# A change to a kernel

A Trainium2 kernel in Tile for eight cores. Each change is traced through the code before it is run; then its result is given, and at the end why.

## The inputs

From the reference program:

~~~python
kernel_name = 'mk_hybrid_d1_jaxref_r8_21788d'
~~~

The reference program's inputs, by name, type and shape, before any split over the cores:

~~~text
L0_attn_a_x: bfloat16 [2, 1024, 256]
L0_attn_a_wq: bfloat16 [256, 256]
L0_attn_a_wk: bfloat16 [256, 64]
L0_attn_a_wv: bfloat16 [256, 64]
L0_attn_a_wo: bfloat16 [256, 256]
L0_attn_b_Wq: bfloat16 [256, 256]
L0_attn_b_bq: bfloat16 [256]
L0_attn_b_Wk: bfloat16 [256, 256]
L0_attn_b_bk: bfloat16 [256]
L0_attn_b_Wv: bfloat16 [256, 256]
L0_attn_b_bv: bfloat16 [256]
L0_attn_b_Wo: bfloat16 [256, 256]
L0_attn_b_bo: bfloat16 [256]
L0_ffn_w_gate_up: bfloat16 [2048, 256]
L0_ffn_w_down: bfloat16 [256, 1024]
~~~

## The kernel

This version passes the check below.

~~~python
from itertools import chain
import ml_dtypes
import numpy as np
import concourse.bass as bass
import concourse.tile as tile
from concourse import mybir
BF = mybir.dt.bfloat16
F32 = mybir.dt.float32
F16 = mybir.dt.float16
ACTF = mybir.ActivationFunctionType
ALU = mybir.AluOpType
AX = mybir.AxisListType
NEG = -1.0e30
PARTS = ((0, 192), (192, 256))
NSUB = (2, 1)
BANKS = (((0, 3, 5), (1, 2, 4)), (tuple(range(8)),))
def pieces(part, bank):
    lo, hi = PARTS[part]
    out, off = [], 0
    for j in BANKS[part][bank]:
        q0 = max(lo, 32 * j)
        out.append((j, off, q0 - lo, hi - q0))
        off += hi - q0
    return out, off
def _f16(a):
    return np.ascontiguousarray(a).astype(np.float16)
def _tables():
    freq = 10000.0 ** (-(np.arange(4) * (2.0 / 8)))
    row = np.arange(128) % 32
    d, quad = row // 4, row % 4
    sign = np.where(d % 2 == 0, -1.0, 1.0)
    def tab(pos, is_b):
        ph = pos[None, :] * freq[d // 2][:, None]
        return np.where(is_b[:, None], sign[:, None] * np.sin(ph), np.cos(ph))
    tk = tab(np.arange(1024).astype(np.float64), quad % 2 == 1)
    percore = np.zeros((4, 128, 256))
    mask = np.zeros((4, 128, 288))
    kap = np.arange(128)
    tau = np.arange(128) % 32
    kb = 4 * (kap % 32) + kap // 32
    for i in range(4):
        percore[i] = tab(4.0 * np.arange(256) + i, quad >= 2)
        mask[i, :, 0:128] = np.where(kap[None] <= 4 * tau[:, None] + i, 0, NEG)
        mask[i, :, 128:256] = np.where(kb[None] <= 4 * tau[:, None] + i, 0, NEG)
        mask[i, :, 256:288] = tau[:, None] == np.arange(32)[None]
    return _f16(tk), _f16(percore), mask.astype(ml_dtypes.bfloat16)
def drive(main, side):
    for _ in main:
        next(side, None)
def drain(gen):
    for _ in gen:
        pass
def input_shard_spec():
    return {"L0_attn_a_x": ("core_a", None, None)}
def kernel(tc, ins, outs):
    _Kernel(tc, ins, outs).run()
class _Kernel:
    def __init__(self, tc, ins, outs):
        self.tc, self.nc, self.ins, self.out = tc, tc.nc, ins, outs[0]
    def run(self):
        tc, nc = self.tc, self.nc
        with (
            tc.sbuf_pool(name="const", bufs=1) as cp,
            tc.sbuf_pool(name="work", bufs=2) as wp,
            tc.psum_pool(name="ps", bufs=1) as pp,
            tc.tile_pool(name="dram", bufs=1, space=bass.MemoryType.DRAM) as dp,
            nc.allow_non_contiguous_dma(reason="small bias loads"),
        ):
            self.cp, self.wp, self.pp, self.dp = cp, wp, pp, dp
            self.loads()
            self.acc = pp.tile([128, 2, 256], F32, name="acc", tag="acc", bufs=1)
            self.nacc = 0
            self.pend = []
            self.done = 0
            with tc.manual_schedule(engines={mybir.EngineType.PE, mybir.EngineType.DVE, mybir.EngineType.Activation}):
                self.body()
    def body(self):
        side = chain(self.project_a(), self.tail_a(0), self.tail_a(1))
        next(side)
        drive(self.attention_a(0), side)
        drive(self.attention_a(1), side)
        self.flush()
        while not self.sent[0]:
            next(side)
        drain(self.project_b(0))
        side = chain(side, self.tail_b(0), self.tail_b(1))
        drive(self.attention_b(0), side)
        self.flush()
        while not self.sent[1]:
            next(side)
        drain(self.project_b(1))
        drive(self.attention_b(1), side)
        self.flush()
        drain(side)
    def loads(self):
        nc, cp, ins = self.nc, self.cp, self.ins
        tk_np, pc_np, mk_np = _tables()
        mk_d = nc.inline_tensor(mk_np, "masks")
        tk_d = nc.inline_tensor(tk_np, "rope_k")
        pc_d = nc.inline_tensor(pc_np, "percore")
        id_d = nc.inline_tensor(_f16(np.eye(128)), "ident")
        self.pid = nc.partition_id()
        self.i = i = self.pid % 4
        self.b = self.pid // 4
        x = ins["L0_attn_a_x"]
        self.x_all = cp.tile([128, 8, 256], BF, name="x_all")
        xv = x[0].rearrange("(j p) d -> p j d", p=128)
        self.w3 = cp.tile([128, 2, 384], BF, name="w3")
        self.xT = cp.tile([128, 2, 1024], BF, name="xT")
        self.tk = cp.tile([128, 1024], F16, name="tk")
        self.pc = cp.tile([128, 256], F16, name="pc")
        self.mk = cp.tile([128, 288], BF, name="mk")
        self.ident = cp.tile([128, 128], F16, name="ident")
        nc.sync.dma_start(out=self.x_all[:, 0:4], in_=xv[:, 0:4])
        for k, (n, a, b) in enumerate((("wk", 256, 320), ("wq", 0, 256), ("wv", 320, 384))):
            nc.scalar.dma_start(out=self.w3[:, :, a:b], in_=ins["L0_attn_a_" + n].rearrange("(c p) n -> p c n", p=128))
        nc.sync.dma_start(out=self.x_all[:, 4:8], in_=xv[:, 4:8])
        nc.sync.dma_start_transpose(out=self.xT[:, :, 0:768], in_=x[0, 0:768])
        nc.scalar.dma_start(out=self.ident[:], in_=id_d[:])
        nc.scalar.dma_start(out=self.tk[:], in_=tk_d[:])
        nc.sync.dma_start_transpose(out=self.xT[:, :, 768:1024], in_=x[0, 768:1024])
        nc.gpsimd.dma_start(
            out=self.pc[:], in_=pc_d[bass.ds(i, 1)].rearrange("o p f -> (o p) f")
        )
        nc.gpsimd.dma_start(
            out=self.mk[:], in_=mk_d[bass.ds(i, 1)].rearrange("o p f -> (o p) f")
        )
        self.ones = cp.tile([128, 128], BF, name="ones")
        nc.vector.memset(self.ones[:], 1.0 / 256)
        self.vauga = cp.tile([128, 8, 8, 32], BF, name="vauga")
        nc.vector.memset(self.vauga[:], 1.0)
        self.wox = cp.tile([128, 8, 256], BF, name="wox")
        nc.vector.memset(self.wox[:], 0.0)
        zero = cp.tile([128, 1024], BF, name="zero")
        nc.vector.memset(zero[:], 0.0)
        self.on = [cp.tile([128, 8, 32], F16, name=f"on{k}") for k in range(2)]
        for t in self.on:
            nc.vector.memset(t[:], 0.0)
        self.eps = cp.tile([128, 1], F32, name="eps")
        nc.vector.memset(self.eps[:], 1e-5)
        self.half = cp.tile([128, 2], F32, name="half")
        nc.vector.memset(self.half[:], -0.5)
        self.bqk = cp.tile([128, 2, 4], BF, name="bqk")
        nc.vector.memset(self.bqk[:], 0.0)
        self.identb = cp.tile([128, 128], BF, name="identb")
        nc.gpsimd.tensor_copy(self.identb[:], self.ident[:])
        self.x_own = []
        self.x2 = [None, None]
        self.hG = [None, None]
        self.sent = [False, False]
        self.KTb = cp.tile([128, 4, 1024], F16, name="KTb")
        self.QTb = cp.tile([128, 4, 256], F16, name="QTb")
        self.hB = cp.tile([128, 2, 1024], F16, name="hB")
        self.OTb = cp.tile([128, 4, 256], F16, name="OTb")
        self.vaugb = cp.tile([128, 8, 16, 32], BF, name="vaugb")
        self.rs = cp.tile([128, 8], F32, name="rsx")
        wo = ins["L0_attn_a_wo"].rearrange("(L g s d) n -> L g d s n", L=2, g=4, s=4)
        for L in range(2):
            for g in range(4):
                nc.sync.dma_start(out=self.wox[32 * g : 32 * g + 8, 4 * L : 4 * L + 4], in_=wo[L, g])
        self.wgu = cp.tile([128, 2, 2048], BF, name="wgu")
        nc.sync.dma_start_transpose(out=self.wgu[:], in_=ins["L0_ffn_w_gate_up"][:])
        self.wd = cp.tile([128, 8, 256], BF, name="wd")
        nc.sync.dma_start_transpose(out=self.wd[:], in_=ins["L0_ffn_w_down"][:])
        self.wqb, self.wkb = (cp.tile([128, 2, 512], BF, name=n) for n in ("wqb", "wkb"))
        for w, dst in (("Wq", self.wqb), ("Wk", self.wkb)):
            pad = self.dp.tile([16, 32 * 256], BF, name="pad" + w)
            nc.sync.dma_start(out=pad[:].rearrange("h (c f) -> (h c) f", c=8), in_=zero[:, 0:1024])
            nc.sync.dma_start(
                out=pad[:, 0:4096], in_=ins["L0_attn_b_" + w].rearrange("(h d) n -> h (d n)", d=16)
            )
            nc.sync.dma_start_transpose(out=dst[:], in_=pad[:].rearrange("h (d n) -> (h d) n", n=256))
        self.wvb = cp.tile([128, 2, 256], BF, name="wvb")
        nc.sync.dma_start_transpose(out=self.wvb[:], in_=ins["L0_attn_b_Wv"][:])
        pad = self.dp.tile([256, 512], BF, name="padWo")
        nc.sync.dma_start(out=pad[:].rearrange("(p c) f -> p (c f)", p=128), in_=zero[:, 0:1024])
        nc.sync.dma_start(
            out=pad[:].rearrange("n (h r) -> n h r", r=32)[:, :, 0:16],
            in_=ins["L0_attn_b_Wo"].rearrange("n (h d) -> n h d", d=16),
        )
        self.wob = cp.tile([128, 4, 256], BF, name="wob")
        nc.sync.dma_start_transpose(out=self.wob[:], in_=pad[:])
        for k, n in enumerate(("bq", "bk")):
            bv = ins["L0_attn_b_" + n].rearrange("(t g d) -> g d t", t=4, g=4)
            for g in range(4):
                nc.sync.dma_start(out=self.bqk[32 * g : 32 * g + 16, k], in_=bv[g])
        self.bvo = cp.tile([128, 2, 256], BF, name="bvo")
        nc.sync.dma_start(out=self.bvo[:, 0], in_=ins["L0_attn_b_bv"][:].partition_broadcast(128))
        nc.sync.dma_start(out=self.bvo[:, 1], in_=ins["L0_attn_b_bo"][:].partition_broadcast(128))
    def slot(self, shape, dt=F32, name="s"):
        return self.pp.tile(shape, dt, name=name, tag="s", bufs=3)
    def ln_T(self, src, part, tag, dt, dst):
        nc, wp = self.nc, self.wp
        ns = NSUB[part]
        n = (PARTS[part][1] - PARTS[part][0]) // ns
        st = wp.tile([n, ns, 6], F32, name="st" + tag, bufs=1)
        mv = wp.tile([n, ns, 2], F32, name="mv" + tag, bufs=1)
        rs = wp.tile([n, ns], F32, name="rs" + tag, bufs=1)
        h = wp.tile([n, ns, 256], dt, name="h" + tag, bufs=1)
        for k in range(ns):
            nc.vector.bn_stats(st[:, k], src[:, k])
        for k in range(ns):
            nc.vector.bn_aggr(mv[:, k], st[:, k])
        nc.gpsimd.tensor_scalar(rs[:], mv[:, :, 1], 1e-5, None, ALU.add)
        nc.gpsimd.tensor_tensor(rs[:], rs[:], self.half[0:n, 0:ns], ALU.pow)
        yield
        yield
        for k in range(ns):
            nc.vector.tensor_scalar(
                h[:, k], src[:, k], mv[:, k, 0:1], rs[:, k : k + 1], ALU.subtract, ALU.mult
            )
        yield
        ps = self.slot([128, 2, 1024], dt, "tp")
        for k in range(ns):
            for c in range(2):
                nc.tensor.transpose(
                    ps[:, c, n * k : n * k + n], h[:, k, 128 * c : 128 * c + 128], self.ident[0:n, 0:n]
                )
        yield
        nc.vector.tensor_copy(dst[:], ps[:, :, 0 : n * ns])
    def attend(self, part, T, hd, kt, qt, vaug, kv_of, ot, mask, scale):
        banks = BANKS[part]
        for t in range(T):
            half = self.nacc % 2
            self.nacc += 1
            for b in range(len(banks)):
                p = self.scores(part, t, b, kt, qt, mask, scale)
                self.pend.append((part, t, b, p, half, hd, vaug, kv_of, ot, b == len(banks) - 1))
                yield
                if len(self.pend) > 2:
                    self.pv(*self.pend.pop(0))
                yield
    def flush(self):
        while self.pend:
            self.pv(*self.pend.pop(0))
    def scores(self, part, t, b, kt, qt, mask, scale):
        nc, wp = self.nc, self.wp
        lo, hi = PARTS[part]
        pcs, W = pieces(part, b)
        ps = [self.slot([128, 2, 512]) for _ in range(2)]
        for j, off, q0, w in pcs:
            diag = 32 * j >= lo
            for g in range(4 if diag else 0):
                nc.tensor.matmul(
                    ps[g // 2][:, g % 2, off : off + 32],
                    mask[32 * g : 32 * g + 32],
                    self.mk[32 * g : 32 * g + 32, 256:288],
                    start=True,
                    stop=False,
                    skip_group_check=True,
                )
            for g in range(4):
                nc.tensor.matmul(
                    ps[g // 2][:, g % 2, off : off + w],
                    kt(g, t, j),
                    qt[32 * g : 32 * g + 32, t, lo + q0 : hi],
                    start=not diag,
                    stop=True,
                    skip_group_check=True,
                )
        out = []
        for pair in range(2):
            p = wp.tile([128, 2, W], BF, name="p", tag=f"p{part}", bufs=8)
            nc.scalar.activation(p[:], ps[pair][:, :, 0:W], ACTF.Exp, scale=scale)
            out.append(p)
        return out
    def pv(self, part, t, b, p, half, hd, vaug, kv_of, ot, last):
        nc, wp = self.nc, self.wp
        lo, hi = PARTS[part]
        nq = hi - lo
        acc = self.acc[:, half]
        jl = hi // 32 - 1
        pcs, W = pieces(part, b)
        for j, off, q0, w in pcs:
            for g in range(4):
                nc.tensor.matmul(
                    acc[32 * g : 32 * g + 32, q0:nq],
                    vaug[:, j, kv_of(g, t)],
                    p[g // 2][:, g % 2, off : off + w],
                    start=(j == 0),
                    stop=(j == jl),
                    skip_group_check=True,
                )
        if not last:
            return
        nb = nq // 32
        tr = wp.tile([128, nb, 32], F32, name="tr", tag=f"tr{part}")
        nc.vector.transpose(tr[:].rearrange("p a b -> p (a b)"), acc[:, 0:nq])
        rl = wp.tile([128, nb, 1], F32, name="rl", tag=f"rl{part}")
        nc.vector.reciprocal(rl[:], tr[:, :, hd : hd + 1])
        on = self.on[t % 2]
        nc.vector.tensor_tensor(
            on[:, 0:nb, 0:hd], tr[:, :, 0:hd], rl[:].to_broadcast([128, nb, hd]), ALU.mult
        )
        nc.vector.transpose(ot[:, t, lo:hi], on[:, 0:nb].rearrange("p a b -> p (a b)"))
        self.done += 1
    def out_proj(self, part, T, first, ot, w):
        lo, hi = PARTS[part]
        ns = NSUB[part]
        n = (hi - lo) // ns
        y = None
        for t in range(T):
            while self.done <= first + t:
                yield
            yield
            if y is None:
                y = self.pp.tile([n, ns, 256], F32, name="y", tag="y", bufs=1)
            for a in range(ns):
                self.nc.tensor.matmul(
                    y[:, a],
                    ot[:, t, lo + n * a : lo + n * a + n],
                    w[:, t],
                    start=(t == 0 and a == 0),
                    stop=(t == T - 1),
                    skip_group_check=True,
                )
        return y
    def norm_ffn(self, x, part, dst, tag):
        nc, wp, pp = self.nc, self.wp, self.pp
        ns = NSUB[part]
        nq = PARTS[part][1] - PARTS[part][0]
        n = nq // ns
        hT = wp.tile([128, 2, nq], F16, name="hT" + tag, bufs=1)
        yield from self.ln_T(x, part, tag, F16, hT)
        yield
        hm = wp.tile([128, 8, nq], BF, name="hm" + tag, bufs=1)
        nb = 512 // (2 * nq)
        y = pp.tile([n, ns, 256], F32, name="y", tag="y", bufs=1)
        def down(ms, me):
            for m in range(ms, me):
                for a in range(ns):
                    nc.tensor.matmul(
                        y[:, a],
                        hm[:, m, n * a : n * a + n],
                        self.wd[:, m],
                        start=(m == 0 and a == 0),
                        stop=(m == 7),
                        skip_group_check=True,
                    )
        def gating(ps, sl, m0, th):
            nbk = sl.stop - sl.start
            L = nb * nq
            sg = wp.tile([128, nbk, L], F32, name="sg", tag=f"sg{part}")
            nc.vector.scalar_tensor_tensor(sg[:], th[:], 1.0, ps[:, sl, 0:L], ALU.add, ALU.mult)
            ms = m0 + sl.start * nb
            nc.vector.tensor_tensor(
                hm[:, ms : ms + nbk * nb].rearrange("p (b m) q -> p b (m q)", b=nbk),
                sg[:], ps[:, sl, L : 2 * L], ALU.mult,
            )
            return ms, ms + nbk * nb
        later = []
        for m0 in range(0, 8, 2 * nb):
            ps = self.slot([128, 2, 512], F32, "gu")
            v = ps[:, :, 0 : 2 * nb * nq].rearrange("p b (k m q) -> p b k m q", k=2, m=nb)
            for b in range(2):
                for mm in range(nb):
                    m = m0 + b * nb + mm
                    for k in range(2):
                        for c in range(2):
                            nc.tensor.matmul(
                                v[:, b, k, mm],
                                self.wgu[:, c, 1024 * k + 128 * m : 1024 * k + 128 * m + 128],
                                hT[:, c],
                                start=(c == 0),
                                stop=(c == 1),
                            )
            todo = []
            for sl in [slice(0, 2)] if nb == 1 else [slice(0, 1), slice(1, 2)]:
                th = wp.tile([128, sl.stop - sl.start, nb * nq], F32, name="th", tag=f"th{part}")
                nc.scalar.activation(th[:], ps[:, sl, 0 : nb * nq], ACTF.Tanh, scale=0.5)
                todo.append((ps, sl, m0, th))
            yield
            later += [gating(*q) for q in todo]
            yield
            while len(later) > 1:
                down(*later.pop(0))
        while later:
            down(*later.pop(0))
        yield
        nc.vector.scalar_tensor_tensor(dst[:], y[:], 0.5, x[:], ALU.mult, ALU.add)
    def project_a(self):
        nc, cp, wp = self.nc, self.cp, self.wp
        x = self.ins["L0_attn_a_x"]
        cm = self.slot([128, 384])
        for c in range(2):
            nc.tensor.matmul(cm[:], self.ones[:], self.w3[:, c], start=(c == 0), stop=(c == 1))
        wck = cp.tile([128, 2, 128], F16, name="wck")
        wcq = cp.tile([128, 2, 256], F16, name="wcq")
        def stats(a, b):
            mv = wp.tile([128, b - a, 2], F32, name="mvx", tag=f"mvx{a}", bufs=1)
            st = wp.tile([128, b - a, 6], F32, name="stx", tag=f"stx{a}", bufs=1)
            for j in range(a, b):
                nc.vector.bn_stats(st[:, j - a], self.x_all[:, j])
                nc.vector.bn_aggr(mv[:, j - a], st[:, j - a])
            return mv
        rs = self.rs
        tkr = cp.tile([128, 1024], F16, name="tkr")
        pcr = cp.tile([128, 256], F16, name="pcr")
        xTo = cp.tile([128, 2, 256], BF, name="xTo")
        def rstd(a, b, mv):
            nc.scalar.activation(rs[:, a:b], mv[:, :, 1], ACTF.Sqrt, bias=self.eps[:])
            nc.vector.reciprocal(rs[:, a:b], rs[:, a:b])
            rh = wp.tile([128, 2, b - a], BF, name="rh", tag=f"rh{a}", bufs=1)
            nc.vector.tensor_copy(rh[:, 0], rs[:, a:b])
            nc.vector.tensor_tensor(rh[:, 1], rs[:, a:b], rh[:, 0], ALU.subtract)
            bc = self.slot([128, 8, 128])
            for j in range(a, b):
                for h in range(2):
                    nc.tensor.matmul(
                        bc[:, j],
                        rh[:, h, j - a : j - a + 1].to_broadcast([128, 128]),
                        self.identb[:],
                        start=(h == 0),
                        stop=(h == 1),
                    )
            bcf = bc[:].rearrange("p j f -> p (j f)")
            nc.vector.tensor_tensor(
                tkr[:, 128 * a : 128 * b], self.tk[:, 128 * a : 128 * b], bcf[:, 128 * a : 128 * b], ALU.mult
            )
            nc.vector.tensor_tensor(
                pcr[:, 32 * a : 32 * b], self.pc[:, 32 * a : 32 * b], self.owned(bcf[:, 128 * a : 128 * b]), ALU.mult
            )
        mv0 = stats(0, 6)
        nc.vector.tensor_tensor(
            wck[:], self.w3[:, :, 256:], cm[:, 256:].unsqueeze(1).to_broadcast([128, 2, 128]), ALU.subtract
        )
        nc.vector.tensor_tensor(
            wcq[:], self.w3[:, :, 0:256], cm[:, 0:256].unsqueeze(1).to_broadcast([128, 2, 256]), ALU.subtract
        )
        wkx = cp.tile([128, 2, 2, 4, 8, 4], F16, name="wkx")
        for c in range(2):
            o = wkx[:, c].rearrange("p L g d (r q) -> p (L g d) r q", r=2)
            w = wck[:, c, 0:64]
            nc.scalar.copy(o[:, :, :, 0], w.unsqueeze(2).to_broadcast([128, 64, 2]))
            oe = wkx[:, c].rearrange("p L g (e f) (r q) -> p (L g e) f r q", f=2, r=2)
            we = w.rearrange("p (e f) -> p e f", f=2)
            for f in range(2):
                nc.scalar.copy(oe[:, :, f, :, 1], we[:, :, 1 - f : 2 - f].to_broadcast([128, 32, 2]))
        wqx = cp.tile([128, 2, 2, 4, 4, 8, 4], F16, name="wqx")
        for s in range(4):
            o = wqx[:, :, :, s].rearrange("p c L g d q -> p (c L) g d q")
            w = wcq[:].rearrange("p c (L g s d) -> p (c L) g s d", L=2, g=4, s=4)[:, :, :, s]
            nc.gpsimd.tensor_copy(o[:, :, :, :, 0:2], w.unsqueeze(4).to_broadcast([128, 4, 4, 8, 2]))
            we = w.rearrange("p k g (e f) -> p k g e f", f=2)
            oe = o.rearrange("p k g (e f) q -> p k g e f q", f=2)
            for f in range(2):
                nc.gpsimd.tensor_copy(
                    oe[:, :, :, :, f, 2:4], we[:, :, :, :, 1 - f : 2 - f].to_broadcast([128, 4, 4, 4, 2])
                )
        for c in range(2):
            nc.scalar.copy(xTo[:, c, 0:192], self.owned(self.xT[:, c, 0:768]))
        rstd(0, 6, mv0)
        KT = self.KTa = cp.tile([128, 2, 1024], F16, name="KTa")
        QT = self.QTa = cp.tile([128, 8, 256], F16, name="QTa")
        self.OTa = cp.tile([128, 8, 256], F16, name="OTa")
        def keys(L):
            ps = self.slot([128, 2, 512], F32, "kps")
            for n in range(2):
                for c in range(2):
                    nc.tensor.matmul(
                        ps[:, n, 0:384],
                        wkx[:, c, L].rearrange("p g d q -> p (g d q)"),
                        self.xT[:, c, 384 * n : 384 * n + 384],
                        start=(c == 0),
                        stop=(c == 1),
                    )
            nc.vector.tensor_tensor(
                KT[:, L, 0:768].rearrange("p (n w) -> p n w", n=2),
                ps[:, :, 0:384],
                tkr[:, 0:768].rearrange("p (n w) -> p n w", n=2),
                ALU.mult,
            )
        def queries(t0, n, part):
            lo, hi = PARTS[part]
            ps = self.slot([128, n, hi - lo], F32, "qps")
            for k in range(n):
                L, s = divmod(t0 + k, 4)
                for c in range(2):
                    nc.tensor.matmul(
                        ps[:, k],
                        wqx[:, c, L, s].rearrange("p g d q -> p (g d q)"),
                        xTo[:, c, lo:hi],
                        start=(c == 0),
                        stop=(c == 1),
                    )
            nc.vector.tensor_tensor(
                QT[:, t0 : t0 + n, lo:hi],
                ps[:],
                pcr[:, lo:hi].unsqueeze(1).to_broadcast([128, n, hi - lo]),
                ALU.mult,
            )
        def values(a, b):
            vps = self.slot([128, 8, 64], F32, "vps")
            for j in range(a, b):
                for c in range(2):
                    nc.tensor.matmul(
                        vps[:, j],
                        self.xT[:, c, 128 * j : 128 * j + 128],
                        wck[:, c, 64:128],
                        start=(c == 0),
                        stop=(c == 1),
                    )
            nc.vector.tensor_tensor(
                self.vauga[:, a:b, :, 0:8],
                vps[:, a:b].rearrange("p j (k d) -> p j k d", d=8),
                rs[:, a:b].unsqueeze(2).unsqueeze(3).to_broadcast([128, b - a, 8, 8]),
                ALU.mult,
            )
        keys(0)
        queries(0, 2, 0)
        yield
        values(0, 6)
        yield
        queries(2, 2, 0)
        yield
        keys(1)
        yield
        queries(4, 2, 0)
        yield
        queries(6, 2, 0)
        mv1 = stats(6, 8)
        for part, (lo, hi) in enumerate(PARTS):
            ns = NSUB[part]
            n = (hi - lo) // ns
            t = cp.tile([n, ns, 256], BF, name=f"x_own{part}")
            xo = x.rearrange("o (t r) d -> (o r) t d", r=4)
            for a in range(ns):
                nc.gpsimd.dma_start(
                    out=t[:, a],
                    in_=xo[bass.ds(self.i, 1), lo + n * a : lo + n * a + n].rearrange("o t d -> (o t) d"),
                )
            self.x_own.append(t)
        for _ in range(8):
            yield
        for c in range(2):
            nc.gpsimd.tensor_copy(xTo[:, c, 192:256], self.owned(self.xT[:, c, 768:1024]))
        nc.vector.tensor_scalar(rs[:, 6:8], mv1[:, :, 1], 1e-5, None, ALU.add)
        nc.gpsimd.tensor_tensor(rs[:, 6:8], rs[:, 6:8], self.half[:], ALU.pow)
        nc.gpsimd.memset(self.vaugb[:], 1.0)
        rh = wp.tile([128, 2, 2], BF, name="rh", tag="rh6", bufs=1)
        nc.vector.tensor_copy(rh[:, 0], rs[:, 6:8])
        nc.vector.tensor_tensor(rh[:, 1], rs[:, 6:8], rh[:, 0], ALU.subtract)
        for _ in range(4):
            yield
        bc = self.slot([128, 2, 128])
        for j in range(2):
            for h in range(2):
                nc.tensor.matmul(
                    bc[:, j],
                    rh[:, h, j : j + 1].to_broadcast([128, 128]),
                    self.identb[:],
                    start=(h == 0),
                    stop=(h == 1),
                )
        bcf = bc[:].rearrange("p j f -> p (j f)")
        nc.vector.tensor_tensor(tkr[:, 768:], self.tk[:, 768:], bcf, ALU.mult)
        nc.vector.tensor_tensor(pcr[:, 192:], self.pc[:, 192:], self.owned(bcf), ALU.mult)
        yield
        values(6, 8)
        yield
        ps = self.slot([128, 2, 256], F32, "kps")
        for L in range(2):
            for c in range(2):
                nc.tensor.matmul(
                    ps[:, L],
                    wkx[:, c, L].rearrange("p g d q -> p (g d q)"),
                    self.xT[:, c, 768:1024],
                    start=(c == 0),
                    stop=(c == 1),
                )
        nc.vector.tensor_tensor(
            KT[:, :, 768:], ps[:], tkr[:, 768:].unsqueeze(1).to_broadcast([128, 2, 256]), ALU.mult
        )
        yield
        queries(0, 8, 1)
    def owned(self, ap):
        return ap.rearrange("p (t r) -> p t r", r=4)[:, :, bass.ds(self.i, 1)].rearrange("p t o -> p (t o)")
    def attention_a(self, part):
        KT = self.KTa
        return self.attend(
            part, 8, 8,
            lambda g, t, j: KT[32 * g : 32 * g + 32, t // 4, 128 * j : 128 * j + 128],
            self.QTa, self.vauga, lambda g, t: 4 * (t // 4) + g, self.OTa,
            self.mk[:, 0:128], 8 ** -0.5,
        )
    def tail_a(self, part):
        nc, cp, wp = self.nc, self.cp, self.wp
        lo, hi = PARTS[part]
        nq, ns = hi - lo, NSUB[part]
        n = nq // ns
        y = yield from self.out_proj(part, 8, 8 * part, self.OTa, self.wox)
        x1 = cp.tile([n, ns, 256], F32, name=f"x1_{part}")
        nc.vector.tensor_tensor(x1[:], y[:], self.x_own[part][:], ALU.add)
        x2 = self.x2[part] = cp.tile([n, ns, 256], F32, name=f"x2_{part}")
        yield from self.norm_ffn(x1, part, x2, f"f1{part}")
        hT3 = cp.tile([128, 2, nq], F16, name=f"hT3_{part}")
        yield from self.ln_T(x2, part, f"l3{part}", F16, hT3)
        hG = cp.tile([128, 8, 2 * nq], F16, name=f"hG{part}")
        self.bcast(hG, hT3[:].rearrange("p c f -> p (c f)"), f"h{part}")
        self.hG[part] = hG
        self.sent[part] = True
        QT = self.QTb
        for t2 in range(2):
            ps = self.slot([128, 2, 512], F32, "qb")
            for k in range(2):
                t = 2 * t2 + k
                for c in range(2):
                    nc.tensor.matmul(
                        ps[:, k, 0:nq],
                        self.wqb[:, c, 128 * t : 128 * t + 128],
                        hT3[:, c],
                        start=(c == 0),
                        stop=(c == 1),
                    )
            nc.vector.tensor_tensor(
                QT[:, 2 * t2 : 2 * t2 + 2, lo:hi],
                ps[:, :, 0:nq],
                self.bqk[:, 0, 2 * t2 : 2 * t2 + 2].unsqueeze(2).to_broadcast([128, 2, nq]),
                ALU.add,
            )
    def project_b(self, part):
        nc = self.nc
        lo, hi = PARTS[part]
        hG, KT, hB = self.hG[part], self.KTb, self.hB
        j0, j1 = lo // 32, hi // 32
        src = hG[:, bass.ds(self.b * 4, 4)].rearrange("p r (c j f) -> p r c j f", c=2, f=32)
        for c in range(2):
            nc.vector.tensor_copy(
                hB[:, c, 128 * j0 : 128 * j1].rearrange("p (j r f) -> p j r f", r=4, f=32),
                src[:, :, c].rearrange("p r j f -> p j r f"),
            )
        nk = 128 * (j1 - j0)
        w = min(nk, 384)
        def keys(t):
            ps = self.slot([128, 2, 512], F32, "kb")
            for m in range(nk // w):
                for c in range(2):
                    nc.tensor.matmul(
                        ps[:, m, 0:w],
                        self.wkb[:, c, 128 * t : 128 * t + 128],
                        hB[:, c, 128 * j0 + w * m : 128 * j0 + w * m + w],
                        start=(c == 0),
                        stop=(c == 1),
                    )
            o = KT[:, t, 128 * j0 : 128 * j1].rearrange("p (m w) -> p m w", w=w)
            if part == 1 and t % 2:
                nc.scalar.activation(o, ps[:, 0 : nk // w, 0:w], ACTF.Identity, bias=self.bqk[:, 1, t : t + 1])
            else:
                nc.vector.tensor_scalar(o, ps[:, 0 : nk // w, 0:w], self.bqk[:, 1, t : t + 1], None, ALU.add)
        def values(a, b):
            ps = self.slot([128, 4, 256], F32, "vb")
            for j in range(a, b):
                for c in range(2):
                    nc.tensor.matmul(
                        ps[:, j - a],
                        hB[:, c, 128 * j : 128 * j + 128],
                        self.wvb[:, c],
                        start=(c == 0),
                        stop=(c == 1),
                    )
            nc.vector.tensor_tensor(
                self.vaugb[:, a:b, :, 0:16],
                ps[:, 0 : b - a].rearrange("p k (h d) -> p k h d", d=16),
                self.bvo[:, 0].rearrange("p (h d) -> p h d", d=16).unsqueeze(1).to_broadcast([128, b - a, 16, 16]),
                ALU.add,
            )
        keys(0)
        yield
        if part == 0:
            values(0, 3)
            yield
            values(3, 6)
        else:
            values(6, 8)
        for t in range(1, 4):
            yield
            keys(t)
    def bcast(self, every, mine, stream):
        n = mine.shape[0]
        with self.tc.collective(
            replica_groups=[list(range(8))], shared_outs=[every[:]], sems=1, stream=stream
        ) as cc:
            (recv,) = cc.sems
            cc.remote_dma_broadcast_einops(every[:], mine, remote_sem=recv, repeat="R p f -> S p R f")
            cc.wait_inc(recv, 16, acquire=[every[:]])
    def attention_b(self, part):
        KT = self.KTb
        return self.attend(
            part, 4, 16,
            lambda g, t, j: KT[32 * g : 32 * g + 32, t, 128 * j : 128 * j + 128],
            self.QTb, self.vaugb, lambda g, t: 4 * t + g, self.OTb,
            self.mk[:, 128:256], 0.25,
        )
    def tail_b(self, part):
        nc, cp = self.nc, self.cp
        lo, hi = PARTS[part]
        nq, ns = hi - lo, NSUB[part]
        n = nq // ns
        y = yield from self.out_proj(part, 4, 16 + 4 * part, self.OTb, self.wob)
        x2b = cp.tile([n, ns, 256], F32, name=f"x2b{part}")
        nc.gpsimd.tensor_tensor(
            x2b[:], self.x2[part][:], self.bvo[0:n, 1].unsqueeze(1).to_broadcast([n, ns, 256]), ALU.add
        )
        x3 = cp.tile([n, ns, 256], F32, name=f"x3_{part}")
        nc.vector.tensor_tensor(x3[:], y[:], x2b[:], ALU.add)
        xo = cp.tile([n, ns, 256], BF, name=f"xo{part}")
        yield from self.norm_ffn(x3, part, xo, f"f2{part}")
        G = cp.tile([n, 8, ns * 256], BF, name=f"G{part}")
        self.bcast(G, xo[:].rearrange("p a d -> p (a d)"), f"o{part}")
        ov = self.out[:, 4 * lo : 4 * hi].rearrange("b (a p i) d -> b a p i d", a=ns, i=4)
        Gv = G[:].rearrange("p (b i) (a d) -> p b a i d", b=2, a=ns)
        for b in range(2):
            for a in range(ns):
                (nc.sync, nc.scalar)[(a + b) % 2 if ns == 1 else a].dma_start(out=ov[b, a], in_=Gv[:, b, a])
~~~

## The check

Each version is built for the chip and then run in the instruction-level simulator with its race detector on. The run must end, and the outputs must be finite and agree with the reference within bounds. A version can fail by a data race, a semaphore race, a deadlock, NaN or inf, wrong values, a read of memory that it has not written, or a refusal by the build. The simulator fills memory that was never written with NaN and refuses most reads of bytes that still belong to an earlier tile. Tile gives a tile its slot at its first write; tiles of one tag take their slots in the order in which the code first writes them, while other ready work may be reordered; a deadlock over slots is found when the kernel is built.

## Change 1, to the kernel above

~~~diff
--- before.py
+++ after.py
@@ -11,9 +11,10 @@
 ALU = mybir.AluOpType
 AX = mybir.AxisListType
 NEG = -1.0e30
-PARTS = ((0, 192), (192, 256))
+PARTS = ((0, 160), (160, 256))
 NSUB = (2, 1)
-BANKS = (((0, 3, 5), (1, 2, 4)), (tuple(range(8)),))
+SPLIT = PARTS[0][1] // 32
+BANKS = ((tuple(range(5)),), ((0, 1, 2, 7), (3, 4, 5, 6)))
 def pieces(part, bank):
     lo, hi = PARTS[part]
     out, off = [], 0
@@ -44,9 +45,10 @@
         mask[i, :, 128:256] = np.where(kb[None] <= 4 * tau[:, None] + i, 0, NEG)
         mask[i, :, 256:288] = tau[:, None] == np.arange(32)[None]
     return _f16(tk), _f16(percore), mask.astype(ml_dtypes.bfloat16)
-def drive(main, side):
+def drive(main, *sides):
     for _ in main:
-        next(side, None)
+        for side in sides:
+            next(side, None)
 def drain(gen):
     for _ in gen:
         pass
@@ -72,26 +74,30 @@
             self.nacc = 0
             self.pend = []
             self.done = 0
-            with tc.manual_schedule(engines={mybir.EngineType.PE, mybir.EngineType.DVE, mybir.EngineType.Activation}):
+            self.ybusy = False
+            with tc.manual_schedule(engines={mybir.EngineType.PE, mybir.EngineType.DVE, mybir.EngineType.Activation, mybir.EngineType.Pool}):
                 self.body()
     def body(self):
-        side = chain(self.project_a(), self.tail_a(0), self.tail_a(1))
-        next(side)
-        drive(self.attention_a(0), side)
-        drive(self.attention_a(1), side)
+        proj = self.project_a()
+        next(proj)
+        first = chain(self.tail_a(0), self.project_b(0))
+        drive(self.attention_a(0), proj, first)
+        drain(proj)
+        drive(self.attention_a(1), first)
         self.flush()
-        while not self.sent[0]:
-            next(side)
-        drain(self.project_b(0))
-        side = chain(side, self.tail_b(0), self.tail_b(1))
-        drive(self.attention_b(0), side)
+        second = self.tail_a(1)
+        for _ in first:
+            next(second)
+        drive(self.attention_b(0), second)
         self.flush()
-        while not self.sent[1]:
-            next(side)
-        drain(self.project_b(1))
-        drive(self.attention_b(1), side)
+        drain(second)
+        first = self.tail_b(0)
+        drive(self.attention_b(1), self.project_b(1), first)
         self.flush()
-        drain(side)
+        second = self.tail_b(1)
+        for _ in second:
+            next(first, None)
+        drain(first)
     def loads(self):
         nc, cp, ins = self.nc, self.cp, self.ins
         tk_np, pc_np, mk_np = _tables()
@@ -99,6 +105,7 @@
         tk_d = nc.inline_tensor(tk_np, "rope_k")
         pc_d = nc.inline_tensor(pc_np, "percore")
         id_d = nc.inline_tensor(_f16(np.eye(128)), "ident")
+        idb_d = nc.inline_tensor(np.eye(128).astype(ml_dtypes.bfloat16), "identb")
         self.pid = nc.partition_id()
         self.i = i = self.pid % 4
         self.b = self.pid // 4
@@ -111,14 +118,17 @@
         self.pc = cp.tile([128, 256], F16, name="pc")
         self.mk = cp.tile([128, 288], BF, name="mk")
         self.ident = cp.tile([128, 128], F16, name="ident")
-        nc.sync.dma_start(out=self.x_all[:, 0:4], in_=xv[:, 0:4])
+        S = SPLIT
+        nc.sync.dma_start(out=self.x_all[:, 0:S], in_=xv[:, 0:S])
         for k, (n, a, b) in enumerate((("wk", 256, 320), ("wq", 0, 256), ("wv", 320, 384))):
             nc.scalar.dma_start(out=self.w3[:, :, a:b], in_=ins["L0_attn_a_" + n].rearrange("(c p) n -> p c n", p=128))
-        nc.sync.dma_start(out=self.x_all[:, 4:8], in_=xv[:, 4:8])
-        nc.sync.dma_start_transpose(out=self.xT[:, :, 0:768], in_=x[0, 0:768])
-        nc.scalar.dma_start(out=self.ident[:], in_=id_d[:])
+        nc.sync.dma_start_transpose(out=self.xT[:, :, 0 : 128 * S], in_=x[0, 0 : 128 * S])
+        self.identb = cp.tile([128, 128], BF, name="identb")
+        nc.scalar.dma_start(out=self.identb[:], in_=idb_d[:])
         nc.scalar.dma_start(out=self.tk[:], in_=tk_d[:])
-        nc.sync.dma_start_transpose(out=self.xT[:, :, 768:1024], in_=x[0, 768:1024])
+        nc.sync.dma_start(out=self.x_all[:, S:8], in_=xv[:, S:8])
+        nc.sync.dma_start_transpose(out=self.xT[:, :, 128 * S :], in_=x[0, 128 * S :])
+        nc.sync.dma_start(out=self.ident[:], in_=id_d[:])
         nc.gpsimd.dma_start(
             out=self.pc[:], in_=pc_d[bass.ds(i, 1)].rearrange("o p f -> (o p) f")
         )
@@ -127,23 +137,22 @@
         )
         self.ones = cp.tile([128, 128], BF, name="ones")
         nc.vector.memset(self.ones[:], 1.0 / 256)
-        self.vauga = cp.tile([128, 8, 8, 32], BF, name="vauga")
-        nc.vector.memset(self.vauga[:], 1.0)
-        self.wox = cp.tile([128, 8, 256], BF, name="wox")
-        nc.vector.memset(self.wox[:], 0.0)
-        zero = cp.tile([128, 1024], BF, name="zero")
-        nc.vector.memset(zero[:], 0.0)
-        self.on = [cp.tile([128, 8, 32], F16, name=f"on{k}") for k in range(2)]
-        for t in self.on:
-            nc.vector.memset(t[:], 0.0)
         self.eps = cp.tile([128, 1], F32, name="eps")
         nc.vector.memset(self.eps[:], 1e-5)
-        self.half = cp.tile([128, 2], F32, name="half")
+        self.half = cp.tile([128, 8], F32, name="half")
         nc.vector.memset(self.half[:], -0.5)
+        self.vauga = cp.tile([128, 8, 8, 32], BF, name="vauga")
+        nc.vector.memset(self.vauga[:, :, :, 8:32], 1.0)
+        warm = self.pp.tile([128, 128], F32, name="warm", tag="s", bufs=3)
+        for _ in range(60):
+            nc.tensor.matmul(warm[:], self.ones[:], self.ones[:], start=True, stop=True)
+        zero = cp.tile([128, 1024], BF, name="zero")
+        nc.gpsimd.memset(zero[:], 0.0)
+        self.on = [cp.tile([128, 8, 32], F16, name=f"on{k}") for k in range(2)]
         self.bqk = cp.tile([128, 2, 4], BF, name="bqk")
-        nc.vector.memset(self.bqk[:], 0.0)
-        self.identb = cp.tile([128, 128], BF, name="identb")
-        nc.gpsimd.tensor_copy(self.identb[:], self.ident[:])
+        self.wox = cp.tile([128, 8, 256], BF, name="wox")
+        for t in (self.wox, *self.on, self.bqk):
+            nc.gpsimd.memset(t[:], 0.0)
         self.x_own = []
         self.x2 = [None, None]
         self.hG = [None, None]
@@ -304,6 +313,9 @@
                 yield
             yield
             if y is None:
+                while self.ybusy:
+                    yield
+                self.ybusy = True
                 y = self.pp.tile([n, ns, 256], F32, name="y", tag="y", bufs=1)
             for a in range(ns):
                 self.nc.tensor.matmul(
@@ -325,6 +337,9 @@
         yield
         hm = wp.tile([128, 8, nq], BF, name="hm" + tag, bufs=1)
         nb = 512 // (2 * nq)
+        while self.ybusy:
+            yield
+        self.ybusy = True
         y = pp.tile([n, ns, 256], F32, name="y", tag="y", bufs=1)
         def down(ms, me):
             for m in range(ms, me):
@@ -378,6 +393,7 @@
             down(*later.pop(0))
         yield
         nc.vector.scalar_tensor_tensor(dst[:], y[:], 0.5, x[:], ALU.mult, ALU.add)
+        self.ybusy = False
     def project_a(self):
         nc, cp, wp = self.nc, self.cp, self.wp
         x = self.ins["L0_attn_a_x"]
@@ -389,44 +405,47 @@
         def stats(a, b):
             mv = wp.tile([128, b - a, 2], F32, name="mvx", tag=f"mvx{a}", bufs=1)
             st = wp.tile([128, b - a, 6], F32, name="stx", tag=f"stx{a}", bufs=1)
-            for j in range(a, b):
-                nc.vector.bn_stats(st[:, j - a], self.x_all[:, j])
-                nc.vector.bn_aggr(mv[:, j - a], st[:, j - a])
+            for j in range(a, b + 1):
+                if j < b:
+                    nc.vector.bn_stats(st[:, j - a], self.x_all[:, j])
+                if j > a:
+                    nc.vector.bn_aggr(mv[:, j - a - 1], st[:, j - a - 1])
             return mv
         rs = self.rs
         tkr = cp.tile([128, 1024], F16, name="tkr")
         pcr = cp.tile([128, 256], F16, name="pcr")
         xTo = cp.tile([128, 2, 256], BF, name="xTo")
-        def rstd(a, b, mv):
-            nc.scalar.activation(rs[:, a:b], mv[:, :, 1], ACTF.Sqrt, bias=self.eps[:])
-            nc.vector.reciprocal(rs[:, a:b], rs[:, a:b])
+        def spread(a, b):
             rh = wp.tile([128, 2, b - a], BF, name="rh", tag=f"rh{a}", bufs=1)
             nc.vector.tensor_copy(rh[:, 0], rs[:, a:b])
             nc.vector.tensor_tensor(rh[:, 1], rs[:, a:b], rh[:, 0], ALU.subtract)
             bc = self.slot([128, 8, 128])
-            for j in range(a, b):
+            for j in range(b - a):
                 for h in range(2):
                     nc.tensor.matmul(
                         bc[:, j],
-                        rh[:, h, j - a : j - a + 1].to_broadcast([128, 128]),
+                        rh[:, h, j : j + 1].to_broadcast([128, 128]),
                         self.identb[:],
                         start=(h == 0),
                         stop=(h == 1),
                     )
-            bcf = bc[:].rearrange("p j f -> p (j f)")
+            return bc[:, 0 : b - a].rearrange("p j f -> p (j f)")
+        def tables(a, b, bcf):
+            nc.vector.tensor_tensor(tkr[:, 128 * a : 128 * b], self.tk[:, 128 * a : 128 * b], bcf, ALU.mult)
             nc.vector.tensor_tensor(
-                tkr[:, 128 * a : 128 * b], self.tk[:, 128 * a : 128 * b], bcf[:, 128 * a : 128 * b], ALU.mult
-            )
-            nc.vector.tensor_tensor(
-                pcr[:, 32 * a : 32 * b], self.pc[:, 32 * a : 32 * b], self.owned(bcf[:, 128 * a : 128 * b]), ALU.mult
-            )
-        mv0 = stats(0, 6)
+                pcr[:, 32 * a : 32 * b], self.pc[:, 32 * a : 32 * b], self.owned(bcf), ALU.mult
+            )
+        mv0 = stats(0, SPLIT)
+        nc.scalar.activation(rs[:, 0:SPLIT], mv0[:, :, 1], ACTF.Sqrt, bias=self.eps[:])
+        nc.vector.reciprocal(rs[:, 0:SPLIT], rs[:, 0:SPLIT])
+        bcf = spread(0, SPLIT)
         nc.vector.tensor_tensor(
             wck[:], self.w3[:, :, 256:], cm[:, 256:].unsqueeze(1).to_broadcast([128, 2, 128]), ALU.subtract
         )
         nc.vector.tensor_tensor(
             wcq[:], self.w3[:, :, 0:256], cm[:, 0:256].unsqueeze(1).to_broadcast([128, 2, 256]), ALU.subtract
         )
+        tables(0, SPLIT, bcf)
         wkx = cp.tile([128, 2, 2, 4, 8, 4], F16, name="wkx")
         for c in range(2):
             o = wkx[:, c].rearrange("p L g d (r q) -> p (L g d) r q", r=2)
@@ -447,9 +466,9 @@
                 nc.gpsimd.tensor_copy(
                     oe[:, :, :, :, f, 2:4], we[:, :, :, :, 1 - f : 2 - f].to_broadcast([128, 4, 4, 4, 2])
                 )
+        n0 = PARTS[0][1]
         for c in range(2):
-            nc.scalar.copy(xTo[:, c, 0:192], self.owned(self.xT[:, c, 0:768]))
-        rstd(0, 6, mv0)
+            nc.scalar.copy(xTo[:, c, 0:n0], self.owned(self.xT[:, c, 0 : 4 * n0]))
         KT = self.KTa = cp.tile([128, 2, 1024], F16, name="KTa")
         QT = self.QTa = cp.tile([128, 8, 256], F16, name="QTa")
         self.OTa = cp.tile([128, 8, 256], F16, name="OTa")
@@ -458,16 +477,16 @@
             for n in range(2):
                 for c in range(2):
                     nc.tensor.matmul(
-                        ps[:, n, 0:384],
+                        ps[:, n, 0 : 2 * n0],
                         wkx[:, c, L].rearrange("p g d q -> p (g d q)"),
-                        self.xT[:, c, 384 * n : 384 * n + 384],
+                        self.xT[:, c, 2 * n0 * n : 2 * n0 * n + 2 * n0],
                         start=(c == 0),
                         stop=(c == 1),
                     )
             nc.vector.tensor_tensor(
-                KT[:, L, 0:768].rearrange("p (n w) -> p n w", n=2),
-                ps[:, :, 0:384],
-                tkr[:, 0:768].rearrange("p (n w) -> p n w", n=2),
+                KT[:, L, 0 : 4 * n0].rearrange("p (n w) -> p n w", n=2),
+                ps[:, :, 0 : 2 * n0],
+                tkr[:, 0 : 4 * n0].rearrange("p (n w) -> p n w", n=2),
                 ALU.mult,
             )
         def queries(t0, n, part):
@@ -506,19 +525,6 @@
                 rs[:, a:b].unsqueeze(2).unsqueeze(3).to_broadcast([128, b - a, 8, 8]),
                 ALU.mult,
             )
-        keys(0)
-        queries(0, 2, 0)
-        yield
-        values(0, 6)
-        yield
-        queries(2, 2, 0)
-        yield
-        keys(1)
-        yield
-        queries(4, 2, 0)
-        yield
-        queries(6, 2, 0)
-        mv1 = stats(6, 8)
         for part, (lo, hi) in enumerate(PARTS):
             ns = NSUB[part]
             n = (hi - lo) // ns
@@ -530,49 +536,52 @@
                     in_=xo[bass.ds(self.i, 1), lo + n * a : lo + n * a + n].rearrange("o t d -> (o t) d"),
                 )
             self.x_own.append(t)
-        for _ in range(8):
-            yield
+        nc.gpsimd.memset(self.vaugb[:, :, :, 16:32], 1.0)
+        keys(0)
+        queries(0, 2, 0)
+        yield
+        values(0, SPLIT)
+        yield
+        queries(2, 2, 0)
+        yield
+        mv1 = stats(SPLIT, 8)
+        yield
+        keys(1)
+        yield
+        queries(4, 2, 0)
+        yield
+        queries(6, 2, 0)
+        yield
         for c in range(2):
-            nc.gpsimd.tensor_copy(xTo[:, c, 192:256], self.owned(self.xT[:, c, 768:1024]))
-        nc.vector.tensor_scalar(rs[:, 6:8], mv1[:, :, 1], 1e-5, None, ALU.add)
-        nc.gpsimd.tensor_tensor(rs[:, 6:8], rs[:, 6:8], self.half[:], ALU.pow)
-        nc.gpsimd.memset(self.vaugb[:], 1.0)
-        rh = wp.tile([128, 2, 2], BF, name="rh", tag="rh6", bufs=1)
-        nc.vector.tensor_copy(rh[:, 0], rs[:, 6:8])
-        nc.vector.tensor_tensor(rh[:, 1], rs[:, 6:8], rh[:, 0], ALU.subtract)
-        for _ in range(4):
-            yield
-        bc = self.slot([128, 2, 128])
-        for j in range(2):
-            for h in range(2):
-                nc.tensor.matmul(
-                    bc[:, j],
-                    rh[:, h, j : j + 1].to_broadcast([128, 128]),
-                    self.identb[:],
-                    start=(h == 0),
-                    stop=(h == 1),
-                )
-        bcf = bc[:].rearrange("p j f -> p (j f)")
-        nc.vector.tensor_tensor(tkr[:, 768:], self.tk[:, 768:], bcf, ALU.mult)
-        nc.vector.tensor_tensor(pcr[:, 192:], self.pc[:, 192:], self.owned(bcf), ALU.mult)
-        yield
-        values(6, 8)
-        yield
-        ps = self.slot([128, 2, 256], F32, "kps")
+            nc.gpsimd.tensor_copy(xTo[:, c, n0:], self.owned(self.xT[:, c, 4 * n0 :]))
+        nc.gpsimd.tensor_scalar(rs[:, SPLIT:], mv1[:, :, 1], 1e-5, None, ALU.add)
+        nc.gpsimd.tensor_tensor(rs[:, SPLIT:], rs[:, SPLIT:], self.half[:, SPLIT:], ALU.pow)
+        yield
+        yield
+        bcf = spread(SPLIT, 8)
+        yield
+        tables(SPLIT, 8, bcf)
+        yield
+        values(SPLIT, 8)
+        yield
+        ps = self.slot([128, 2, 512], F32, "kps")
+        nk = 4 * (256 - n0)
         for L in range(2):
             for c in range(2):
                 nc.tensor.matmul(
-                    ps[:, L],
+                    ps[:, L, 0:nk],
                     wkx[:, c, L].rearrange("p g d q -> p (g d q)"),
-                    self.xT[:, c, 768:1024],
+                    self.xT[:, c, 4 * n0 :],
                     start=(c == 0),
                     stop=(c == 1),
                 )
         nc.vector.tensor_tensor(
-            KT[:, :, 768:], ps[:], tkr[:, 768:].unsqueeze(1).to_broadcast([128, 2, 256]), ALU.mult
-        )
-        yield
-        queries(0, 8, 1)
+            KT[:, :, 4 * n0 :], ps[:, :, 0:nk], tkr[:, 4 * n0 :].unsqueeze(1).to_broadcast([128, 2, nk]), ALU.mult
+        )
+        yield
+        queries(0, 4, 1)
+        yield
+        queries(4, 4, 1)
     def owned(self, ap):
         return ap.rearrange("p (t r) -> p t r", r=4)[:, :, bass.ds(self.i, 1)].rearrange("p t o -> p (t o)")
     def attention_a(self, part):
@@ -591,6 +600,7 @@
         y = yield from self.out_proj(part, 8, 8 * part, self.OTa, self.wox)
         x1 = cp.tile([n, ns, 256], F32, name=f"x1_{part}")
         nc.vector.tensor_tensor(x1[:], y[:], self.x_own[part][:], ALU.add)
+        self.ybusy = False
         x2 = self.x2[part] = cp.tile([n, ns, 256], F32, name=f"x2_{part}")
         yield from self.norm_ffn(x1, part, x2, f"f1{part}")
         hT3 = cp.tile([128, 2, nq], F16, name=f"hT3_{part}")
@@ -621,6 +631,8 @@
     def project_b(self, part):
         nc = self.nc
         lo, hi = PARTS[part]
+        for _ in range(5 if part == 0 else 0):
+            yield
         hG, KT, hB = self.hG[part], self.KTb, self.hB
         j0, j1 = lo // 32, hi // 32
         src = hG[:, bass.ds(self.b * 4, 4)].rearrange("p r (c j f) -> p r c j f", c=2, f=32)
@@ -630,7 +642,7 @@
                 src[:, :, c].rearrange("p r j f -> p j r f"),
             )
         nk = 128 * (j1 - j0)
-        w = min(nk, 384)
+        w = nk // 2 if nk > 512 else nk
         def keys(t):
             ps = self.slot([128, 2, 512], F32, "kb")
             for m in range(nk // w):
@@ -643,7 +655,7 @@
                         stop=(c == 1),
                     )
             o = KT[:, t, 128 * j0 : 128 * j1].rearrange("p (m w) -> p m w", w=w)
-            if part == 1 and t % 2:
+            if t % 2 == 0:
                 nc.scalar.activation(o, ps[:, 0 : nk // w, 0:w], ACTF.Identity, bias=self.bqk[:, 1, t : t + 1])
             else:
                 nc.vector.tensor_scalar(o, ps[:, 0 : nk // w, 0:w], self.bqk[:, 1, t : t + 1], None, ALU.add)
@@ -669,9 +681,9 @@
         if part == 0:
             values(0, 3)
             yield
-            values(3, 6)
+            values(3, 5)
         else:
-            values(6, 8)
+            values(5, 8)
         for t in range(1, 4):
             yield
             keys(t)
@@ -703,6 +715,7 @@
         )
         x3 = cp.tile([n, ns, 256], F32, name=f"x3_{part}")
         nc.vector.tensor_tensor(x3[:], y[:], x2b[:], ALU.add)
+        self.ybusy = False
         xo = cp.tile([n, ns, 256], BF, name=f"xo{part}")
         yield from self.norm_ffn(x3, part, xo, f"f2{part}")
         G = cp.tile([n, 8, ns * 256], BF, name=f"G{part}")
~~~

### Trace

1. Hunks in order, with what each touches.
 - `PARTS`, `SPLIT = 5`, `BANKS`: query parts are now 160 and 96 wide. This affects PSUM offsets in `s` slots and the `p0`/`p1` tags.
 - `drive(main, *sides)`: several side generators per step.
 - `ybusy`, and Pool added to `manual_schedule`: tag `y`, and Pool order.
 - `body`: new interleaving of the projections, attentions and tails.
 - `loads`: split of `x_all`/`xT` at 5 blocks, `identb` from DRAM, `half` widened to 8, partial `vauga` memset, 60 `warm` matmuls in tag `s`, and memsets moved to gpsimd.
 - `out_proj`, `norm_ffn`, tails: waits on and clears of `ybusy`.
 - `project_a`: `stats` reordered, `rstd` split into `spread` and `tables`, widths from `n0 = 160`, `vaugb` memset only on 16:32, and `queries` in two halves for part 1.
 - `project_b`: five leading yields for part 0, `w`, the engine choice, `values(3, 5)` and `values(5, 8)`.

2. Do the new score widths fit? In part 0 the widths are 160+128+96+64+32 = 480 fp32. In part 1, bank 0 has j = 0,1,2 at 96 and j = 7 at q0 = 64, width 32, total 320. Bank 1 has j = 3,4,5 at 96 and j = 6 at 64, total 352. All are at most 512, one PSUM bank per half. The `p` tags only exchange sizes (480 and 352 wide), so their total space is unchanged.

3. Accumulation: `start=(j == 0)` covers all of `q0:nq` and comes first in bank 0. `stop=(j == jl)` now falls in bank 0 (j = 7), with j = 3..6 added afterwards. The Trainium skill (PSUM) says the last flag has no observable effect and that a matmul without the first flag adds where the bit is set. `pv` is FIFO, so no other start in that bank comes between. The sums are right.

4. PSUM budget: `s` is 3 slots of two banks, `acc` is one bank and `y` at most 2 KiB, so 8 banks. `warm` uses an `s` slot, has no reader, and ends with its matmuls. `cm` and the first `bc` occupy two slots, and both are read before `keys(0)` needs more.

5. Can the split `spread`/`tables` deadlock slots? The second `bc` lives over one yield, during which `scores` may take two slots, making three. The `gu` and `tp` tiles in `first` likewise live over one yield beside at most two score tiles. At the time of `bc`, `first` is still in `out_proj`, which takes only `y`. This closes.

6. Projection timing in `attention_a(0)`. `next(proj)` has emitted `keys(0)` and `queries(0, 2, 0)` before the first scores. Side calls then give: 1 values, 2 queries(2,2), 3 stats, 4 keys(1), 5 queries(4,2), 6 queries(6,2), 9 spread, 10 tables, 11 values(5,8), 14 the end. Scores for t = 2 follow call 4 and those for t = 4 follow call 8, so Q and K exist. The first `pv` follows call 5, and `values(0, SPLIT)` was call 1. Before `attention_a(1)` stands `drain(proj)`, so its j = 5..7 are written.

7. `next(second)` has no default; does it raise? Counting `first`: the t = 7 projection comes at step 5 of the 32 steps of `attention_a(1)`, the first `gu` at step 10, the end of the first norm at 19, `bcast` at 23, `keys(0)` of `project_b(0)` at 28, values at 29 and 30, `keys(1)` at 31 and `keys(2)` at 32. The loop `for _ in first` then emits `keys(3)` and ends with no call of `next(second)`. No exception arises, and `KTb` holds all four t for j < 5 before `attention_b(0)`.

8. `ybusy`: `out_proj` sets it and each tail clears it after reading `y`; `norm_ffn` sets it and clears it after `dst`. The only two concurrent users are `tail_b(0)` and `tail_b(1)`, and the last loop advances both, so the holder always moves. There is no endless loop.

9. Row sums and zeros: `vauga` gets 8:32 from the memset and 0:8 from `values`; `vaugb` gets 16:32 and 0:16 likewise. `half` of width 8 serves `self.half[:, SPLIT:]` and `[0:n, 0:ns]`. `on`, `wox` and `bqk` are fully memset on Pool. Each byte has a writer.

10. FFN with nq = 96: `nb = 512 // 192 = 2`, `m0` is 0 then 4, L = 192, and 2L = 384 fits a bank. `hm` blocks 0..7 are all filled. With nq = 160, nb is 1 as before. `w` is 320 for `nk = 640` and 384 for `nk = 384`, each within one bank.

11. The last attention: `drive(self.attention_b(1), self.project_b(1), first)`. The old body had `drain(self.project_b(1))` before this drive; that line is gone. Does the side run before the first scores? `drive` reads `for _ in main:` and only inside it `next(side, None)`. The first trip therefore runs `attend` up to its first yield, which comes after `p = self.scores(part, t, b, kt, qt, mask, scale)` with part 1, t = 0, b = 0.

12. Which keys does that call read? `BANKS[1][0]` is (0, 1, 2, 7). For j = 7, `kt(g, 0, 7)` is `KTb[32g:32g+32, 0, 896:1024]`. Who has written it? `project_b(0)` wrote `KT[:, t, 128 * j0 : 128 * j1]` with j0 = 0 and j1 = 5, columns 0:640. Columns 640:1024 are written only by `project_b(1)`, whose body has not begun: calling a generator function runs nothing. `KTb` has no memset in `loads`.

13. Could the scheduler move the write ahead? The read is traced before the write, so the later write is a write after read and must follow it. PE is also in `manual_schedule`. `KTb` is a `const` tile, the only one of its name in a pool that stays open for the whole kernel, so no earlier tile's valid data is meant to be there. The matmul takes 128 unwritten columns as its stationary operand on all four g. The result lands in `ps` columns 288:320, and `Exp` over `0:W` with W = 320 carries it into `p`.

14. Extent: after step 1, `project_b(1)` emits hB and `keys(0)`, then values, then `keys(1)` and `keys(2)` on calls 3 and 4. Scores for t = 0, b = 1 come after call 2, and for t = 1, b = 0 after call 4. Only the very first scores are early, but they are early on every schedule.

15. Weighing: arithmetic, banks, slots and `ybusy` close. The certain fault is the read of `KTb[..., 896:1024]` at t = 0 before any write. The unwritten bytes are NaN in the simulator, so the same fault can also show as NaN in the scores or in `p`, but the first event is the unwritten read. The forecast is a failure by a read of never-written memory, with NaN as the other way it may be reported.

Verdict before the run: it reads memory that it has not written, or goes out of bounds (chance of passing: 4 in 100).

### Result

The version read memory that it had not written, or went out of bounds.

~~~text
concourse.bass_interp.WorkerFailure: Worker process crashed during simulation: 1 (exit code 1), 2 (exit code 1), 3 (exit code 1), 4 (exit code 1), 5 (exit code 1), 6 (exit code 1), 7 (exit code 1), 8 (exit code 1)
Worker 1 raised RuntimeError: Attempt to read data for sbuf tensor KTb_211 (id: 23) accessed memory that's uninitialized
(The other workers' errors are in this exception's `raised`, and on stderr.)
~~~

## Trying a fix

Step 12 found this fault: `KTb_211` in the message is `KTb`, and the first scores read its columns 896:1024 before `project_b(1)` has begun. Its hB copies and `keys(0)` must come first; one `next` on that generator supplies exactly them and leaves the rest interleaved.

~~~diff
--- before.py
+++ after.py
@@ -93,5 +93,7 @@
         drain(second)
         first = self.tail_b(0)
-        drive(self.attention_b(1), self.project_b(1), first)
+        proj = self.project_b(1)
+        next(proj)
+        drive(self.attention_b(1), proj, first)
         self.flush()
         second = self.tail_b(1)
~~~

Part 1 has no leading yield, so `next(proj)` writes `KTb` columns 640:1024 for t = 0. Then call 1 emits `values(5, 8)`, and calls 2, 3 and 4 emit `keys(1)`, `keys(2)` and `keys(3)`. Scores for t = 1 come after call 4, the first `pv` after call 5. Each projection takes its `s` slot and names its reader within one call, so no slot cycle appears. A fault in the final tails or a race, hidden by the early stop, is the remaining risk. Chance of passing: 86 in 100.

The patched version passed the check.

The pass confirms that the keys exist before the first scores, and that no second fault which the check can find lay behind the refused read. It does not show how the version behaves on a chip, where it was not run. The patch cures the fault. It gives up only the overlap of the `hB` copies and `keys(0)` with the first scores. A `drive` that calls its sides first would also mend this, but would shift every other drive.

## Why change 1 failed

The rule that decides the case is that SBUF bytes must be written before they are read. The check states it, and the message shows it enforced. A generator call executes nothing, so naming a producer as a side of `drive` orders nothing before the first trip of `main`. Before the change, `drain(self.project_b(1))` protected the scores.

A chip would be harmed too (not run). By the code, the scores would use whatever bytes lay there, and the diagonal mask hides only some of those keys.

The trace in hindsight. The forecast was right. Steps 11 and 12 decided it, and both hold.

Recounted: widths 480, 320 and 352; 32 steps in `attention_a(1)`; keys for t = 1 and 2 at calls 3 and 4 in the failing order.

The result settles the doubt left open in step 15: the simulator refused the read itself, not a NaN downstream. The path through `Exp` in step 13 was not reached. The pass of the patched version fits step 14, that only the first scores were early, and the conclusions of steps 2 to 10 on widths, banks, slots and `ybusy`.

To carry over. When a drained producer generator becomes a side of `drive`, compare what each trip of the consumer reads with what the side calls made before it have written. Before the first trip there are none, so include every block of the first bank, such as j = 7, which the new bank split keeps in that first trip.
